# A change to a kernel

A Trainium2 kernel in raw Bass. Each change is traced through the code before it is run; then its result is given, and at the end why.

## The inputs

The reference program's inputs, by name, type and shape:

~~~text
x: float32 [2, 512, 1024]
ctx_4096: float32 [2, 1024, 1024]
L0_attn_Wqkv: float32 [1024, 768]
L0_attn_bqkv: float32 [768]
L0_attn_Wo: float32 [256, 1024]
L0_attn_bo: float32 [1024]
L0_xattn_x1_scale: float32 [1]
L0_xattn_x1_zp: float32 [1]
L0_xattn_x2_scale: float32 [1]
L0_xattn_x2_zp: float32 [1]
L0_ffn_c1_w: float32 [16, 1024]
L0_ffn_c2_w: float32 [3584, 16]
L0_ffn_w1: float32 [3584, 1024]
L0_ffn_w2t: float32 [3584, 1024]
~~~

## The kernel

This version passes the check below. Parts that the changes do not touch are left out, as marked.

~~~python
from contextlib import ExitStack
import concourse.bass as bass
from concourse import mybir
P = 128
F32 = mybir.dt.float32
F32R = mybir.dt.float32r
BF16 = mybir.dt.bfloat16
ALU = mybir.AluOpType
ACT = mybir.ActivationFunctionType
AX = mybir.AxisListType
KB = 1024
BANK = 512
U1_BANK = 5
RING = 6
EPS = 1e-5
ROUND = 12582912.0
QMAX = 255.0
CENTRE = 128.0
def job_order():
    both = lambda kind, a: [(kind, a, 0), (kind, a, 1)]
    jobs = both("T1", 0) + both("T1", 1) + both("T1", 2) + [("V", 0, 0)] + both("T1", 3) + [("V", 0, 1)]
    jobs += [("Q", 0, 0), ("Q", 0, 1)] + both("T1", 4) + [("Q", 0, 2)] + both("T1", 5)
    jobs += [("Q", 0, 3)] + both("T1", 6) + both("T1", 7)
    jobs += [("S", 0, i) for i in range(4)]
    jobs += [("Q", 1, c) for c in range(4)] + both("V", 1)
# ... lines 26 to 35 left out
    jobs += both("T3", 0) + both("T3", 1) + both("XA", 7)
    for t in range(2, 6):
        jobs += both("T3", t)
    jobs += [("U", 0)] + both("T3", 6) + both("T3", 7)
    return jobs
JOBS = job_order()
NJ = len(JOBS)
HIDDEN_0 = [(0, 0), (1, 0), (0, 1), (1, 1), (2, 0), (3, 0), (2, 1), (3, 1)]
HIDDEN = [(0, 0), (0, 1), (1, 0), (1, 1), (2, 0), (3, 0), (2, 1), (3, 1)]
CHAINS = [(0, 0, 2), (0, 2, 2), (0, 4, 4), (1, 0, 4), (1, 4, 2), (1, 6, 2), (2, 0, 4), (2, 4, 2), (2, 6, 2)]
W_ORDER = (2, 0, 1)
HI_KINDS = ("T1", "Q", "V", "PT", "O", "T3")
def nth(*job):
    return JOBS.index(job)
def last_in(b):
    return max(n for n in range(NJ) if n % RING == b)
def nth_hi(*job):
    return sum(j[0] in HI_KINDS for j in JOBS[:nth(*job)])
def nth_chain(rnd, t):
    return next(n for n, (r, first, count) in enumerate(CHAINS) if r == rnd and first <= t < first + count)
def decoder_layer(nc, x_in, ctx_in, wqkv, bqk, bv, wo, bo, s1, z1, s2, z2, c1, c2, w1, w2, out):
    D = x_in.shape[2]
    NT = x_in.shape[0]
    NB = 2
    TB = NT // NB
    KD = D // P
    HD = wqkv.shape[3]
    DC = HD // P
    RANK = c1.shape[2]
    SLOTS = P // RANK
    BLK = 64
    NG = c2.shape[0]
    GH = c2.shape[2]
    GJ = GH // P
    SB = TB * P
    SCALE = 1.0 / 16.0
    assert (D, NT, HD, GH, SB, HD ** 0.5) == (1024, 8, 256, BANK, BANK, 1 / SCALE)
    base = (nc.sbuf_base + 31) // 32 * 32
    def at(name, kb, shape, dt):
        t = nc.alloc_sbuf_tensor_at(name, shape, dt, offset=base + int(kb * KB))
        size = 2 if dt == BF16 else 4
        for d in shape[1:]:
            size *= d
        assert base + int(kb * KB) + size <= nc.sbuf_usable_end, name
        return t
    x = at("x", 0, [P, NT, D], F32)
    xT_hi = [at(f"xT_hi{b}", 32 + 32 * b, [P, KD, SB], F32R) for b in range(NB)]
    xT_lo = [at(f"xT_lo{b}", 48 + 32 * b, [P, KD, SB], F32R) for b in range(NB)]
    W_hi = at("W_hi", 96, [P, 3, KD, HD], F32R)
    W_lo = at("W_lo", 120, [P, 3, KD, HD], F32R)
    W_raw = at("W_raw", 168, [P, 3, KD, HD], F32)
    q_hi, q_lo, k_hi, k_lo, v_hi, v_lo = (
        [at(f"{n}{b}", 144 + 24 * b + 4 * i, [P, TB, HD] if n[0] == "v" else [P, DC, SB], F32R) for b in range(NB)]
        for i, n in enumerate(("q_hi", "q_lo", "k_hi", "k_lo", "v_hi", "v_lo")))
# ... lines 90 to 127 left out
    bv_b = at("bv_b", 204, [P, HD], F32)
    smalls = [205.0]
    def small(name, shape, dt):
        t = at(name, smalls[0], shape, dt)
        size = 2 if dt == BF16 else 4
        for d in shape[1:]:
            size *= d
        smalls[0] += (size + 31) // 32 * 32 / KB
        return t
    id_f = small("id_f", [P, P], F32)
    id_b = small("id_b", [P, P], BF16)
    bqk_s = small("bqk_s", [P, 2 * DC], F32)
    uncentre = small("uncentre", [P, 1], F32)
    stats = small("stats", [P, NT, 12], F32)
    eps = small("eps", [P, 1], F32)
    eps_root = small("eps_root", [P, 1], F32)
    sdev = small("sdev", [P, NT], F32)
    rinv = small("rinv", [P, NT], F32)
    rstd = small("rstd", [P, NT], F32)
    nmr = small("nmr", [P, NT], F32)
    qp = small("qp", [P, 4], F32)
    qd = small("qd", [P, 8], F32)
    inv1, inv2, s12, d1, d2, cs, rb_mul, rb_add = (qd[:, i:i + 1] for i in range(8))
    smax = small("smax", [P, NT], F32)
    nbias = small("nbias", [P, NT], F32)
    qmul = small("qmul", [P, NT], F32)
    qadd = small("qadd", [P, NT], F32)
    psum_row = small("psum_row", [P, NT], F32)
    q1_sum = small("q1_sum", [P, NT], F32)
    pinv = small("pinv", [P, NT], F32)
    rowbias = small("rowbias", [P, NT], F32)
    mslot = small("mslot", [P, 2], F32)
    bmax = small("bmax", [P, GH // BLK], F32)
    cmax = small("cmax", [P, GH // BLK], BF16)
    with ExitStack() as ctx:
        bank = [ctx.enter_context(nc.psum_tensor(f"bank{i}", [P, BANK], F32)) for i in range(8)]
        score_bank = bank[6]
        mv = score_bank[:, 0:2 * NT].rearrange("p (t m) -> p t m", m=2)
        newt, root, rstd_ps, nmr_ps = (score_bank[:, (2 + i) * NT:(3 + i) * NT] for i in range(4))
        u_bank = [bank[nth("U", 0) % RING], bank[U1_BANK]]
        q1T_bank = bank[7][:, :].bitcast(BF16)
        maskT_bank = bank[7][:, 0:BANK // 2].bitcast(BF16)
        def sem(name):
            return ctx.enter_context(nc.semaphore(name))
        x_loaded = [sem(f"x_loaded{t}") for t in range(NT)]
        W_loaded = [[sem(f"W_loaded{i}_{h}") for h in range(2)] for i in range(3)]
        bias_loaded = sem("bias_loaded")
        qp_loaded = sem("qp_loaded")
# ... lines 176 to 186 left out
        mm_done = sem("mm_done")
        hi_done = sem("hi_done")
        bank_free = sem("bank_free")
        vec = sem("vec")
        mv_done = sem("mv_done")
        eps_ready = sem("eps_ready")
        sdev_ready = sem("sdev_ready")
        rstd_ready = sem("rstd_ready")
        normed = sem("normed")
        vbias_added = sem("vbias_added")
        W_hi_done = sem("W_hi_done")
        W_lo_done = sem("W_lo_done")
        bo_added = sem("bo_added")
        nbias_ready = sem("nbias_ready")
        exp_done = sem("exp_done")
        Wo_hi_done = sem("Wo_hi_done")
        Wo_lo_done = sem("Wo_lo_done")
        ctx_scaled = sem("ctx_scaled")
        ctx_rounded = sem("ctx_rounded")
        q2_done = sem("q2_done")
        q1_rounded = sem("q1_rounded")
# ... lines 208 to 223 left out
        c2_done = sem("c2_done")
        score_done = sem("score_done")
        score_read = sem("score_read")
        pick_ready = sem("pick_ready")
        maskT_done = sem("maskT_done")
        maskT_copied = sem("maskT_copied")
        relu_masked = sem("relu_masked")
        h_hi_done = sem("h_hi_done")
        def job_bank(*job):
            return bank[nth(*job) % RING]
        PER = 2 * GJ + 2 * NT
        WSEQ = [("w1", 0), ("w1", 1), ("w2", 0), ("w2", 1), ("w1", 2), ("w2", 2), ("w1", 3), ("w2", 3)]
        NW = len(WSEQ)
        UNIT_BANK = [(0, 1, 4, 5, 2, 3)[u % 6] for u in range(2 * NT)]
        def hidden_nth(g, j, half):
            return g * PER + (NJ + hidden_pos(g, j, half))
        def unit_nth(g, u):
            return g * PER + (NJ + 2 * GJ + u)
        def hidden_pos(g, j, half):
            return (HIDDEN_0 if isinstance(g, int) and g == 0 else HIDDEN).index((j, half))
        def prev_unit_on(b):
            return max(u for u in range(2 * NT) if UNIT_BANK[u] == b)
        block = ctx.enter_context(nc.Block())
        @block.sync
        def _(sp):
            def load_x(*tiles):
                for t in tiles:
                    sp.dma_start(x[:, t, :], x_in[t]).then_inc(x_loaded[t], 16)
            def load_W(i):
                for h in range(2):
                    k = slice(h * KD // 2, (h + 1) * KD // 2)
                    sp.dma_start(W_raw[:, i, k, :], wqkv[i][:, k, :]).then_inc(W_loaded[i][h], 16)
            load_x(0, 1)
            load_W(W_ORDER[0])
            load_x(2, 3)
            for dst, src in ((bqk_s[:, :], bqk), (bv_b[:, :], bv.partition_broadcast(P)),
                             (bo_b[:, :], bo.partition_broadcast(P))):
                sp.dma_start(dst, src).then_inc(bias_loaded, 16)
            load_W(W_ORDER[1])
            load_x(4, 5)
            load_W(W_ORDER[2])
            load_x(6, 7)
            for i, src in enumerate((s1, z1, s2, z2)):
                sp.dma_start(qp[:, i:i + 1], src.partition_broadcast(P)).then_inc(qp_loaded, 16)
            sp.wait_ge(mm_done, nth("T1", 7, 1) + 1)
            for i in range(NB * KD):
                if i >= 4:
                    sp.wait_ge(q2_done, i - 3)
                sp.dma_start(ctx_slot[i % 4], ctx_in[i]).then_inc(ctx_loaded[i % 4], 16)
            def load_w(which, j, g, slot):
                src = w1 if which == "w1" else w2
                sp.dma_start(w_raw[:, slot, :], src[g * GJ + j]).then_inc(w_loaded[slot], 16)
            def load_c2(g):
                for i in range(SLOTS):
                    sp.dma_start(c2_raw[RANK * i:RANK * (i + 1), :], c2[g]).then_inc(c2_loaded, 16)
            sp.wait_ge(mm_done, nth("O", 1, 1) + 1)
            load_w(*WSEQ[0], 0, 0)
            load_w(*WSEQ[1], 0, 1)
            sp.wait_ge(mm_done, nth("WO", 7, 1) + 1)
            sp.dma_start(c1_raw[:, :, :], c1).then_inc(c1_loaded, 16)
            sp.wait_ge(q1_done, NT)
            load_c2(0)
            def group(g, last):
                if not last:
                    sp.wait_ge(c2_done, g + 1)
                    load_c2(g + 1)
                for i in range(NW - 2 if last else NW):
                    sp.wait_ge(w_lo_done, g * NW + (i + 1))
                    which, j = WSEQ[(i + 2) % NW]
                    load_w(which, j, g + 1 if i + 2 >= NW else g, i % 2)
# ... lines 294 to 303 left out
            sp.wait_ge(stored, 16 * (NT + 1))
        @block.gpsimd
        def _(pool):
            nc.gpsimd.memset(id_f[:, :], 0.0).then_inc(ident_zeroed, 1)
            pool.wait_ge(ident_zeroed, 1)
            nc.gpsimd.affine_select(out=id_f[:, :], in_=id_f[:, :], compare_op=ALU.not_equal, fill=1.0,
                                    base=0, pattern=[[-1, P]], channel_multiplier=1).then_inc(ident_ready, 1)
            for n, i in enumerate(W_ORDER):
                for h in range(2):
                    pool.wait_ge(W_hi_done, 2 * n + h + 1)
                    k = slice(h * KD // 2, (h + 1) * KD // 2)
                    nc.gpsimd.tensor_tensor(W_lo[:, i, k, :], W_raw[:, i, k, :], W_hi[:, i, k, :].bitcast(F32),
                                            ALU.subtract).then_inc(W_lo_done, 1)
            pool.wait_ge(bias_loaded, 48)
            for t in range(NT):
                pool.wait_ge(normed, t + 1)
                nc.gpsimd.tensor_tensor(x[:, t, :], x[:, t, :], bo_b[:, :], ALU.add).then_inc(bo_added, 1)
            def sum_q2(b):
                s = q2_sum[:, b, :]
                if b == 0:
                    pool.wait_ge(pairs_added, 1)
                    pool.wait_ge(Wo_lo_done, 1)
                    tiles = [pairs[:, i, :] for i in range(KD // 2)]
                else:
                    pool.wait_ge(q2_done, 2 * KD)
                    tiles = [q2[b][:, i, :] for i in range(KD)]
                add = tiles[0]
                for i in range(1, len(tiles)):
                    if i == len(tiles) - 1:
                        nc.gpsimd.tensor_tensor(s, add, tiles[i], ALU.add).then_inc(q2_summed, 1)
                    else:
                        nc.gpsimd.tensor_tensor(s, add, tiles[i], ALU.add).then_inc(summing, 1)
                        pool.wait_ge(summing, i + (KD // 2 - 2 if b else 0))
                        add = s.bitcast(F32)
            def cut_Wo():
                pool.wait_ge(Wo_hi_done, 1)
                nc.gpsimd.tensor_tensor(Wo_lo[:, :, :], Wo_raw[:, :, :], Wo_hi[:, :, :].bitcast(F32),
                                        ALU.subtract).then_inc(Wo_lo_done, 1)
            for i in range(NB * KD):
                pool.wait_ge(ctx_rounded, i + 1)
                if i == KD:
                    pool.wait_ge(mm_done, nth("Q", 1, 3) + 1)
                nc.gpsimd.tensor_scalar(q2[i // KD][:, i % KD, :], ctx_slot[i % 4], -(ROUND + CENTRE), 1.0,
                                        ALU.add, ALU.mult).then_inc(q2_done, 1)
                if i == NB * KD - 3:
                    cut_Wo()
                    sum_q2(0)
            sum_q2(1)
            def add_corr(t):
                pool.wait_ge(normed, NT + t + 1)
                pool.wait_ge(bank_free, nth("CB", t // TB, 1) + 1)
                nc.gpsimd.tensor_tensor(x[:, t, :], x[:, t, :], corr[:, t // TB, :], ALU.add).then_inc(corr_added, 1)
            def add_rowbias(t):
                pool.wait_ge(rowbias_ready, t + 1)
                pool.wait_ge(normed, 2 * NT + t + 1)
                nc.gpsimd.tensor_scalar(x[:, t, :], x[:, t, :], rowbias[:, t:t + 1], 1.0, ALU.add,
                                        ALU.mult).then_inc(rowbias_added, 1)
            for t in range(NT):
                add_corr(t)
# ... lines 363 to 365 left out
            def cut_w(g, i):
                which, j = WSEQ[i % NW]
                pool.wait_ge(w_hi_done, g * NW + (i + 1))
                hi, lo = (w1_hi[:, j % 2], w1_lo[:, j % 2]) if which == "w1" else (w2_hi[:, j], w2_lo[:, j])
                raw = w_raw[:, i % 2, :]
                if which == "w1":
                    raw = raw.rearrange("p (k m) -> p k m", k=KD)
                nc.gpsimd.tensor_tensor(lo, raw, hi.bitcast(F32), ALU.subtract).then_inc(w_lo_done, 1)
# ... lines 374 to 383 left out
        def _(act):
            def roots(rnd, t):
                n = nth_chain(rnd, t)
                s = slice(t, t + CHAINS[n][2])
                act.wait_ge(mv_done, rnd * NT + s.stop)
                nc.scalar.activation(sdev[:, s], mv[:, s, 1], ACT.Sqrt, bias=eps[:, 0:1],
                                     scale=4.0).then_inc(sdev_ready, 1)
            def norm(rnd, t):
                act.wait_ge(rstd_ready, nth_chain(rnd, t) + 1)
                if rnd == 0 and t >= 2:
                    act.wait_ge(mm_done, nth("T1", t - 2, 1) + 1)
                if rnd == 1 and t < 2:
                    act.wait_ge(q2_done, 2 * KD - 1 + t)
                if rnd == 1 and t >= 2:
                    act.wait_ge(q1_done, t - 1)
                if rnd == 2 and t >= 4:
                    act.wait_ge(mm_done, nth("T3", t - 4, 1) + 1)
                dst = xn3[t % 4][:, :] if rnd == 2 else xn[:, t % 2, :]
                mul, add = (qmul, qadd) if rnd == 1 else (rstd, nmr)
                func = ACT.Relu if rnd == 1 else ACT.Identity
                nc.scalar.activation(dst, x[:, t, :], func, bias=add[:, t:t + 1],
                                     scale=mul[:, t:t + 1]).then_inc(normed, 1)
            def hi_T(rnd, t, h):
                job = ("T1" if rnd == 0 else "T3", t, h)
                act.wait_ge(mm_done, nth(*job) + 1)
                nc.scalar.activation(
                    xT_hi[t // TB][:, 4 * h:4 * h + 4, (t % TB) * P:(t % TB + 1) * P],
                    job_bank(*job)[:, :].rearrange("p (k m) -> p k m", k=4), ACT.Copy).then_inc(hi_done, 1)
            def hi_W(i, h):
                act.wait_ge(W_loaded[i][h], 16)
                k = slice(h * KD // 2, (h + 1) * KD // 2)
                nc.scalar.activation(W_hi[:, i, k, :], W_raw[:, i, k, :], ACT.Copy).then_inc(W_hi_done, 1)
            def hi_Q(b, c):
                act.wait_ge(mm_done, nth("Q", b, c) + 1)
                if b == 0 and c == 0:
                    act.wait_ge(bias_loaded, 48)
                if b == 1 and c == 0:
                    act.wait_ge(W_lo_done, 6)
                dst = (q_hi if c < DC else k_hi)[b]
                nc.scalar.activation(dst[:, c % DC, :], job_bank("Q", b, c)[:, :], ACT.Identity,
                                     bias=bqk_s[:, c:c + 1], scale=1.0).then_inc(hi_done, 1)
            def hi_V(b, i):
                act.wait_ge(vbias_added, 2 * b + i + 1)
                nc.scalar.activation(v_hi[b][:, 2 * i:2 * i + 2, :],
                                     job_bank("V", b, i)[:, :].rearrange("p (t d) -> p t d", t=2),
                                     ACT.Copy).then_inc(hi_done, 1)
            def exp(b, i):
                n = b * TB + i
                act.wait_ge(nbias_ready, n + 1)
                if b == 0 and i == 0:
                    act.wait_ge(mm_done, nth("V", 0, 1) + 1)
                if b == 1:
                    act.wait_ge(mm_done, nth("PT", 0, i) + 1)
                nc.scalar.activation(probs[:, i, :], job_bank("S", b, i)[:, :], ACT.Exp, bias=nbias[:, n:n + 1],
                                     scale=SCALE, accum_out=psum_row[:, n:n + 1]).then_inc(exp_done, 1)
            def hi_PT(b, i):
                act.wait_ge(mm_done, nth("PT", b, i) + 1)
                nc.scalar.activation(pT_hi[:, :, i * P:(i + 1) * P],
                                     job_bank("PT", b, i)[:, :].rearrange("p (k m) -> p k m", k=TB),
                                     ACT.Copy).then_inc(hi_done, 1)
            def hi_O(b, c):
                act.wait_ge(mm_done, nth("O", b, c) + 1)
                nc.scalar.activation(oT_hi[:, c, :], job_bank("O", b, c)[:, :], ACT.Copy).then_inc(hi_done, 1)
            def scale_ctx(i):
                act.wait_ge(ctx_loaded[i % 4], 16 * (i // 4 + 1))
                nc.scalar.activation(ctx_slot[i % 4], ctx_slot[i % 4], ACT.Relu, bias=qp[:, 3:4],
                                     scale=inv2).then_inc(ctx_scaled, 1)
            def copy_q1T(t):
                act.wait_ge(q1T_done, t + 1)
                if t >= 2:
                    act.wait_ge(mm_done, nth("XA", t - 2, 1) + 1)
                nc.scalar.activation(q1T[:, t % 2, :, :], q1T_bank.rearrange("p (k m) -> p k m", k=KD),
                                     ACT.Copy).then_inc(q1T_copied, 1)
            def centre_q1(t):
                act.wait_ge(q1_rounded, t + 1)
                if t == 0:
                    act.wait_ge(uncentre_ready, 1)
                    act.wait_ge(q2_summed, 1)
                if t >= 4:
                    act.wait_ge(q1T_done, t - 3)
                nc.scalar.activation(q1[:, t % 4, :], xn[:, t % 2, :], ACT.Identity, bias=uncentre[:, 0:1], scale=1.0,
                                     accum_out=q1_sum[:, t:t + 1]).then_inc(q1_done, 1)
            def hi_w(g, i):
                which, j = WSEQ[i % NW]
                act.wait_ge(w_loaded[i % 2], g * (16 * NW // 2) + 16 * (i // 2 + 1))
                if which == "w1":
                    gg, jj = (g + i // NW, j - 2) if j >= 2 else (g + i // NW - 1, j + 2)
                    if isinstance(gg, int) and gg < 0:
                        act.wait_ge(mm_done, nth("O", 0, 1) + 1)
                    else:
                        act.wait_ge(mm_done, hidden_nth(gg, jj, 1) + 1)
# ... lines 475 to 479 left out
                if which == "w1":
                    raw = raw.rearrange("p (k m) -> p k m", k=KD)
                nc.scalar.activation(dst, raw, ACT.Copy).then_inc(w_hi_done, 1)
            def copy_maskT(g, t):
                act.wait_ge(maskT_done, g * NT + (t + 1))
                if not (isinstance(g, int) and g == 0):
                    act.wait_ge(relu_masked, g * 2 * GJ)
                nc.scalar.activation(maskT[:, :, t * P:(t + 1) * P],
                                     maskT_bank.rearrange("p (j m) -> p j m", j=GJ),
                                     ACT.Copy).then_inc(maskT_copied, 1)
            def hi_h(g, j, half):
                act.wait_ge(relu_masked, g * 2 * GJ + (hidden_pos(g, j, half) + 1))
                nc.scalar.activation(h_hi[:, j, half * SB:(half + 1) * SB], bank[2 * (j % 2) + half][:, :],
                                     ACT.Copy).then_inc(h_hi_done, 1)
            def both(f, *a):
                f(*a, 0)
                f(*a, 1)
            act.wait_ge(eps_ready, 1)
            nc.scalar.activation(eps_root[:, :], eps[:, 0:1], ACT.Sqrt)
            roots(0, 0)
            hi_W(W_ORDER[0], 0)
            norm(0, 0)
            norm(0, 1)
            hi_W(W_ORDER[0], 1)
            both(hi_T, 0, 0)
            both(hi_T, 0, 1)
            roots(0, 2)
            norm(0, 2)
            norm(0, 3)
            both(hi_T, 0, 2)
            both(hi_W, W_ORDER[1])
            hi_V(0, 0)
            both(hi_T, 0, 3)
            both(hi_W, W_ORDER[2])
            hi_V(0, 1)
            roots(0, 4)
            norm(0, 4)
            norm(0, 5)
            hi_Q(0, 0)
            hi_Q(0, 1)
# ... lines 520 to 539 left out
            hi_V(1, 1)
            act.wait_ge(mm_done, nth("V", 1, 1) + 1)
            act.dma_start(Wo_raw[:, :, :], wo).then_inc(Wo_loaded, 16)
            for i in range(TB):
                hi_PT(0, i)
            act.wait_ge(Wo_loaded, 16)
            nc.scalar.activation(Wo_hi[:, :, :], Wo_raw[:, :, :], ACT.Copy).then_inc(Wo_hi_done, 1)
            for i in range(TB):
                exp(1, i)
# ... lines 549 to 641 left out
        def _(dve):
            chained = [0]
            def link(ins, off=0):
                chained[0] += 1
                ins.then_inc(vec, 1)
                dve.wait_ge(vec, chained[0] + off)
            def free(ins):
                ins.then_inc(bank_free, 1)
            def stats_of(t, kind=None):
                for n in range(2):
                    if kind:
                        dve.wait_ge(bank_free, nth(kind, t, n) + 1)
                    ins = nc.vector.bn_stats(stats[:, t, 6 * n:6 * n + 6], x[:, t, n * BANK:(n + 1) * BANK])
                link(ins)
                nc.vector.bn_aggr(mv[:, t, :], stats[:, t, :]).then_inc(mv_done, 1)
            def norm_scale(rnd, t):
                n = nth_chain(rnd, t)
                s = slice(t, t + CHAINS[n][2])
                mean, var = mv[:, s, 0], mv[:, s, 1]
                dve.wait_ge(sdev_ready, n + 1)
                link(nc.vector.reciprocal(rinv[:, s], sdev[:, s]))
                link(nc.vector.scalar_tensor_tensor(newt[:, s], var, EPS, rinv[:, s], ALU.add, ALU.mult))
                link(nc.vector.scalar_tensor_tensor(root[:, s], sdev[:, s], 0.25, newt[:, s], ALU.mult, ALU.add))
                if rnd == 1:
                    link(nc.vector.reciprocal(rstd_ps[:, s], root[:, s]))
                    link(nc.vector.tensor_scalar(qmul[:, s], rstd_ps[:, s], inv1, None, ALU.mult))
                    link(nc.vector.scalar_tensor_tensor(nmr_ps[:, s], mean, -1.0, qmul[:, s], ALU.mult, ALU.mult))
                    nc.vector.tensor_scalar(qadd[:, s], nmr_ps[:, s], qp[:, 1:2], None,
                                            ALU.add).then_inc(rstd_ready, 1)
                else:
                    link(nc.vector.reciprocal(rstd[:, s], root[:, s]))
                    nc.vector.scalar_tensor_tensor(nmr[:, s], mean, -1.0, rstd[:, s], ALU.mult,
                                                   ALU.mult).then_inc(rstd_ready, 1)
            def lo_T(rnd, t):
                for h in range(2):
                    job = ("T1" if rnd == 0 else "T3", t, h)
                    dve.wait_ge(hi_done, nth_hi(*job) + 1)
                    k, m = slice(4 * h, 4 * h + 4), slice((t % TB) * P, (t % TB + 1) * P)
                    free(nc.vector.tensor_tensor(
                        xT_lo[t // TB][:, k, m], job_bank(*job)[:, :].rearrange("p (k m) -> p k m", k=4),
                        xT_hi[t // TB][:, k, m].bitcast(F32), ALU.subtract))
            def lo_Q(b, c):
                dve.wait_ge(hi_done, nth_hi("Q", b, c) + 1)
                hi, lo = (q_hi, q_lo) if c < DC else (k_hi, k_lo)
                free(nc.vector.scalar_tensor_tensor(
                    lo[b][:, c % DC, :], job_bank("Q", b, c)[:, :], bqk_s[:, c:c + 1],
                    hi[b][:, c % DC, :].bitcast(F32), ALU.add, ALU.subtract))
            def lo_V(b, i):
                pv = job_bank("V", b, i)[:, :].rearrange("p (t d) -> p t d", t=2)
                dve.wait_ge(mm_done, nth("V", b, i) + 1)
                nc.vector.tensor_tensor(
                    pv, pv, bv_b[:, :].rearrange("p (o d) -> p o d", o=1).to_broadcast([P, 2, HD]),
                    ALU.add).then_inc(vbias_added, 1)
                dve.wait_ge(hi_done, nth_hi("V", b, i) + 1)
                free(nc.vector.tensor_tensor(v_lo[b][:, 2 * i:2 * i + 2, :], pv,
                                             v_hi[b][:, 2 * i:2 * i + 2, :].bitcast(F32), ALU.subtract))
            def maxima(b):
                for i in range(TB):
                    n = b * TB + i
                    dve.wait_ge(mm_done, nth("S", b, i) + 1)
                    link(nc.vector.reduce_max(smax[:, n:n + 1], job_bank("S", b, i)[:, :], AX.X))
                    nc.vector.tensor_scalar(nbias[:, n:n + 1], smax[:, n:n + 1], -SCALE, None,
                                            ALU.mult).then_inc(nbias_ready, 1)
            def inverse_sums(b):
                for i in range(TB):
                    n = b * TB + i
                    dve.wait_ge(exp_done, n + 1)
                    free(nc.vector.reciprocal(pinv[:, n:n + 1], psum_row[:, n:n + 1]))
            def lo_PT(b, i):
                dve.wait_ge(hi_done, nth_hi("PT", b, i) + 1)
                m = slice(i * P, (i + 1) * P)
                free(nc.vector.tensor_tensor(pT_lo[:, :, m],
                                             job_bank("PT", b, i)[:, :].rearrange("p (k m) -> p k m", k=TB),
                                             pT_hi[:, :, m].bitcast(F32), ALU.subtract))
            def lo_O(b, c):
                dve.wait_ge(hi_done, nth_hi("O", b, c) + 1)
                free(nc.vector.tensor_tensor(oT_lo[:, c, :], job_bank("O", b, c)[:, :],
                                             oT_hi[:, c, :].bitcast(F32), ALU.subtract))
            def add_WO(t):
                dve.wait_ge(bo_added, t + 1)
                for n in range(2):
                    dve.wait_ge(mm_done, nth("WO", t, n) + 1)
                    c = slice(n * BANK, (n + 1) * BANK)
                    free(nc.vector.scalar_tensor_tensor(x[:, t, c], job_bank("WO", t, n)[:, :], pinv[:, t:t + 1],
                                                        x[:, t, c], ALU.mult, ALU.add))
            def round_ctx(i):
                r = ctx_slot[i % 4]
                dve.wait_ge(ctx_scaled, i + 1)
                nc.vector.tensor_scalar(r, r, QMAX, ROUND, ALU.min, ALU.add).then_inc(ctx_rounded, 1)
            def round_q1(t):
                r = xn[:, t % 2, :]
                dve.wait_ge(normed, NT + t + 1)
                nc.vector.tensor_scalar(r, r, QMAX, ROUND, ALU.min, ALU.add).then_inc(q1_rounded, 1)
            def copy_CB(b):
                for n in range(2):
                    dve.wait_ge(mm_done, nth("CB", b, n) + 1)
                    free(nc.vector.tensor_scalar(corr[:, b, n * BANK:(n + 1) * BANK], job_bank("CB", b, n)[:, :],
                                                 cs, None, ALU.mult))
            def row_biases():
                dve.wait_ge(q1_done, NT)
                nc.vector.tensor_scalar(rowbias[:, :], q1_sum[:, :], rb_mul, rb_add, ALU.mult,
                                        ALU.add).then_inc(rowbias_ready, NT)
            def add_XA(t):
                dve.wait_ge(corr_added, t + 1)
                for n in range(2):
                    c = slice(n * BANK, (n + 1) * BANK)
                    dve.wait_ge(mm_done, nth("XA", t, n) + 1)
                    free(nc.vector.scalar_tensor_tensor(x[:, t, c], job_bank("XA", t, n)[:, :], s12, x[:, t, c],
                                                        ALU.mult, ALU.add))
# ... lines 751 to 762 left out
            def stack_u(b):
                link(nc.vector.tensor_scalar(u_hi[:, :], u_hi[:, :], mslot[:, 0:1], None, ALU.mult))
                nc.vector.scalar_tensor_tensor(u_stack[:, b * SB:(b + 1) * SB], u_lo[:, :], mslot[:, 1:2],
                                               u_hi[:, :], ALU.mult, ALU.add).then_inc(u_stacked, 1)
            def cut_c2(g, off=0):
                dve.wait_ge(c2_loaded, g * (16 * SLOTS) + 16 * SLOTS)
                half = slice(P // 2, P)
                link(nc.vector.tensor_copy(c2_stack[:, :], c2_raw[:, :]), off)
                nc.vector.tensor_tensor(c2_stack[half, :], c2_raw[half, :], c2_stack[half, :].bitcast(F32),
                                        ALU.subtract).then_inc(c2_done, 1)
            def pick_first(g, t, off=0):
                sc = score_bank[:, :].rearrange("p (b w) -> p b w", w=BLK)
# ... lines 775 to 792 left out
            def relu_mask(g, j, half):
                pb = bank[2 * (j % 2) + half]
                dve.wait_ge(mm_done, hidden_nth(g, j, half) + 1)
                dve.wait_ge(maskT_copied, g * NT + TB * (half + 1))
                nc.vector.scalar_tensor_tensor(pb[:, :], pb[:, :], 0.0, maskT[:, j, half * SB:(half + 1) * SB],
                                               ALU.max, ALU.mult).then_inc(relu_masked, 1)
            def lo_h(g, j, half):
                dve.wait_ge(h_hi_done, g * 2 * GJ + (hidden_pos(g, j, half) + 1))
                s = slice(half * SB, (half + 1) * SB)
                free(nc.vector.tensor_tensor(h_lo[:, j, s], bank[2 * (j % 2) + half][:, :],
                                             h_hi[:, j, s].bitcast(F32), ALU.subtract))
            def add_unit(g, u):
                t, n = divmod(u, 2)
                c = slice(n * BANK, (n + 1) * BANK)
                dve.wait_ge(mm_done, unit_nth(g, u) + 1)
                if n == 0:
                    dve.wait_ge(rowbias_added, t + 1)
                free(nc.vector.tensor_tensor(x[:, t, c], bank[UNIT_BANK[u]][:, :], x[:, t, c], ALU.add))
            nc.vector.memset(eps[:, :], 4 * EPS).then_inc(eps_ready, 1)
            nc.vector.memset(uncentre[:, :], -(ROUND + CENTRE)).then_inc(uncentre_ready, 1)
            def first_stats(*tiles):
                for t in tiles:
                    dve.wait_ge(x_loaded[t], 16)
                    stats_of(t)
            first_stats(0, 1)
            norm_scale(0, 0)
            first_stats(2, 3)
            lo_T(0, 0)
            norm_scale(0, 2)
            lo_T(0, 1)
            dve.wait_ge(bias_loaded, 48)
            lo_T(0, 2)
            lo_V(0, 0)
            lo_T(0, 3)
            first_stats(4, 5, 6, 7)
            lo_V(0, 1)
            norm_scale(0, 4)
            lo_Q(0, 0)
            lo_Q(0, 1)
            lo_T(0, 4)
            lo_Q(0, 2)
# ... lines 834 to 844 left out
            link(nc.vector.tensor_tensor(rb_mul, s12, d2, ALU.mult))
            nc.vector.scalar_tensor_tensor(rb_add, rb_mul, float(D), d1, ALU.mult, ALU.mult).then_inc(qp_ready, 1)
            maxima(0)
            inverse_sums(0)
            dve.wait_ge(ident_ready, 1)
            nc.vector.tensor_copy(id_b[:, :], id_f[:, :]).then_inc(id_b_ready, 1)
            slots = id_f[:, :].rearrange("p (a s c) -> p s a c", a=SLOTS // 2, s=2)
            for s in range(2):
# ... lines 853 to 862 left out
            lo_V(1, 1)
            nc.vector.tensor_scalar(ones_r[:, :], id_f[:, :], 0.0, 1.0, ALU.mult, ALU.add).then_inc(ones_r_ready, 1)
            for i in range(TB):
                lo_PT(0, i)
            maxima(1)
            dve.wait_ge(q2_done, KD)
            nc.vector.tensor_tensor(pairs[:, :, :], q2[0][:, 0:KD // 2, :], q2[0][:, KD // 2:KD, :],
                                    ALU.add).then_inc(pairs_added, 1)
            inverse_sums(1)
            lo_O(0, 0)
# ... lines 873 to 978 left out
        def _(pe):
            def take_bank(*job):
                n = nth(*job)
                if n >= RING:
                    pe.wait_ge(bank_free, n - RING + 1)
            def made(*job):
                pe.wait_ge(bank_free, nth(*job) + 1)
            def split_mm(dst, pairs, between=lambda n: None):
                for n, ((ah, al), (bh, bl)) in enumerate(pairs):
                    between(n)
                    nc.tensor.matmul(dst, ah, bh, start=n == 0, stop=False)
                    nc.tensor.matmul(dst, ah, bl, start=False, stop=False)
                    last = nc.tensor.matmul(dst, al, bh, start=False, stop=n == len(pairs) - 1)
                return last
            def transpose_norm(rnd, t):
                pe.wait_ge(normed, rnd * NT + t + 1)
                for h in range(2):
                    job = ("T1" if rnd == 0 else "T3", t, h)
                    take_bank(*job)
                    for k in range(4):
                        c = slice((4 * h + k) * P, (4 * h + k + 1) * P)
                        src = xn3[t % 4][:, c] if rnd == 2 else xn[:, t % 2, c]
                        last = nc.tensor.transpose(job_bank(*job)[:, k * P:(k + 1) * P], src, id_f[:, :])
                    last.then_inc(mm_done, 1)
            def project_qk(b, c):
                take_bank("Q", b, c)
                if b == 0:
                    pe.wait_ge(W_lo_done, 2 * W_ORDER.index(c // DC) + 2)
                m = slice((c % DC) * P, (c % DC + 1) * P)
                split_mm(job_bank("Q", b, c)[:, :],
                         [((W_hi[:, c // DC, k, m], W_lo[:, c // DC, k, m]), (xT_hi[b][:, k, :], xT_lo[b][:, k, :]))
                          for k in range(KD)]).then_inc(mm_done, 1)
            def project_v(b, i, halfway=lambda: None):
                take_bank("V", b, i)
                def second_half(n):
                    if n == KD // 2:
                        pe.wait_ge(W_lo_done, 2)
                for s in range(2):
                    if s == 1:
                        halfway()
                    if b == 0:
                        pe.wait_ge(W_lo_done, 1)
                        made("T1", 2 * i + s, 1)
                    m = slice((2 * i + s) * P, (2 * i + s + 1) * P)
                    last = split_mm(job_bank("V", b, i)[:, s * HD:(s + 1) * HD],
                                    [((xT_hi[b][:, k, m], xT_lo[b][:, k, m]), (W_hi[:, 2, k, :], W_lo[:, 2, k, :]))
                                     for k in range(KD)], second_half)
                last.then_inc(mm_done, 1)
            def scores(b, i):
                take_bank("S", b, i)
                if i == 0:
                    made("Q", b, 3)
                m = slice(i * P, (i + 1) * P)
                split_mm(job_bank("S", b, i)[:, :],
                         [((q_hi[b][:, c, m], q_lo[b][:, c, m]), (k_hi[b][:, c, :], k_lo[b][:, c, :]))
                          for c in range(DC)]).then_inc(mm_done, 1)
            def transpose_probs(b, i):
                take_bank("PT", b, i)
                pe.wait_ge(exp_done, b * TB + i + 1)
                for k in range(TB):
                    last = nc.tensor.transpose(job_bank("PT", b, i)[:, k * P:(k + 1) * P],
                                               probs[:, i, k * P:(k + 1) * P], id_f[:, :])
                last.then_inc(mm_done, 1)
            def mix_values(b, c):
                take_bank("O", b, c)
                if c == 0:
                    made("PT", b, TB - 1)
                m = slice(c * P, (c + 1) * P)
                split_mm(job_bank("O", b, c)[:, :],
                         [((v_hi[b][:, k, m], v_lo[b][:, k, m]), (pT_hi[:, k, :], pT_lo[:, k, :]))
                          for k in range(TB)]).then_inc(mm_done, 1)
# ... lines 1050 to 1061 left out
            def column_sums(b):
                pe.wait_ge(ones_r_ready, 1)
                pe.wait_ge(q2_summed, b + 1)
                for n in range(2):
                    take_bank("CB", b, n)
                    nc.tensor.matmul(job_bank("CB", b, n)[:, :], ones_r[:, :], q2_sum[:, b, n * BANK:(n + 1) * BANK],
                                     start=True, stop=True).then_inc(mm_done, 1)
            def transpose_q1(t):
                pe.wait_ge(q1_done, t + 1)
                if t > 0:
                    pe.wait_ge(q1T_copied, t)
                for k in range(KD):
                    last = nc.tensor.transpose(q1T_bank[:, k * P:(k + 1) * P], q1[:, t % 4, k * P:(k + 1) * P],
                                               id_b[:, :])
                last.then_inc(q1T_done, 1)
# ... lines 1077 to 1106 left out
            def score_tile(g, t):
                if t == 0:
                    pe.wait_ge(c2_done, g + 1)
                if isinstance(g, int) and g == 0:
                    if t == 0:
                        pe.wait_ge(u_stacked, 1)
                    else:
                        pe.wait_ge(score_read, t)
                    if t == TB:
                        pe.wait_ge(u_stacked, 2)
                else:
                    pe.wait_ge(score_read, g * NT + t)
                nc.tensor.matmul(score_bank[:, :], u_stack[:, t * P:(t + 1) * P], c2_stack[:, :],
                                 start=True, stop=True).then_inc(score_done, 1)
            def transpose_pick(g, t):
                pe.wait_ge(pick_ready, g * NT + (t + 1))
                if isinstance(g, int) and g == 0:
                    if t > 0:
                        pe.wait_ge(maskT_copied, t)
                else:
                    pe.wait_ge(maskT_copied, g * NT + t)
                for j in range(GJ):
                    last = nc.tensor.transpose(maskT_bank[:, j * P:(j + 1) * P], pick[:, j * P:(j + 1) * P], id_b[:, :])
                last.then_inc(maskT_done, 1)
            def hidden(g, j, half, between=lambda n: None):
# ... lines 1132 to 1139 left out
                pairs = [((w1_hi[:, j % 2, k, :], w1_lo[:, j % 2, k, :]), (xT_hi[half][:, k, :], xT_lo[half][:, k, :]))
                         for k in range(KD)]
                split_mm(bank[b][:, :], pairs, between).then_inc(mm_done, 1)
            def unit_part(u, js):
                t, n = divmod(u, 2)
# ... lines 1145 to 1151 left out
            def take_unit_bank(g, u):
                if u >= 6:
                    pe.wait_ge(bank_free, unit_nth(g, u - 6) + 1)
                elif UNIT_BANK[u] < 4:
                    b = UNIT_BANK[u]
                    pe.wait_ge(bank_free, hidden_nth(g, GJ - 2 + b // 2, b % 2) + 1)
# ... lines 1158 to 1172 left out
                    if u % 2 == 0 and not last_group:
                        score_tile(g + 1, u // 2 - 1)
                        transpose_pick(g + 1, u // 2 - 2)
                    take_unit_bank(g, u)
                    unit_part(u, range(GJ)).then_inc(mm_done, 1)
                if not last_group:
                    score_tile(g + 1, NT - 1)
                    transpose_pick(g + 1, NT - 2)
            pe.wait_ge(ident_ready, 1)
            transpose_norm(0, 0)
            transpose_norm(0, 1)
            project_v(0, 0, lambda: transpose_norm(0, 2))
            transpose_norm(0, 3)
            project_v(0, 1)
            project_qk(0, 0)
            project_qk(0, 1)
            transpose_norm(0, 4)
            project_qk(0, 2)
            transpose_norm(0, 5)
            project_qk(0, 3)
            transpose_norm(0, 6)
# ... lines 1194 to 1233 left out
            def masks_in(steps):
                def between(n):
                    if n in steps:
                        picked, scored = steps[n]
                        if picked is not None:
                            transpose_pick(0, picked)
                        if scored is not None:
                            score_tile(0, scored)
                return between
# ... lines 1243 to 1258 left out
def kernel(x, ctx_4096, L0_attn_Wqkv, L0_attn_bqkv, L0_attn_Wo, L0_attn_bo, L0_xattn_x1_scale, L0_xattn_x1_zp,
# ... lines 1260 to 1265 left out
    B, S, D = x.shape
    HD = D // 4
# ... lines 1268 to 1287 left out
    args = [nc.dram_tensor(n, a.shape, mybir.dt.from_np(a.dtype), kind="ExternalInput").ap() for n, a in arrays.items()]
    out = nc.dram_tensor("out", (nt, P, D), F32, kind="ExternalOutput").ap()
# ... lines 1290 to 1293 left out
~~~

## The check

Each version is built for the chip and then run in the instruction-level simulator with its race detector on. The run must end, and the outputs must be finite and agree with the reference within bounds. A version can fail by a data race, a semaphore race, a deadlock, NaN or inf, wrong values, a read of memory that it has not written, or a refusal by the build. The simulator fills memory that was never written with NaN and refuses most reads of bytes that still belong to an earlier tile.

## Change 1, to the kernel above

~~~diff
--- before.py
+++ after.py
@@ -13,6 +13,7 @@
 U1_BANK = 5
 RING = 6
 EPS = 1e-5
+WARM = 44
 ROUND = 12582912.0
 QMAX = 255.0
 CENTRE = 128.0
@@ -42,7 +43,7 @@
 NJ = len(JOBS)
 HIDDEN_0 = [(0, 0), (1, 0), (0, 1), (1, 1), (2, 0), (3, 0), (2, 1), (3, 1)]
 HIDDEN = [(0, 0), (0, 1), (1, 0), (1, 1), (2, 0), (3, 0), (2, 1), (3, 1)]
-CHAINS = [(0, 0, 2), (0, 2, 2), (0, 4, 4), (1, 0, 4), (1, 4, 2), (1, 6, 2), (2, 0, 4), (2, 4, 2), (2, 6, 2)]
+CHAINS = [(0, 0, 1), (0, 1, 1), (0, 2, 1), (0, 3, 1), (0, 4, 4), (1, 0, 4), (1, 4, 2), (1, 6, 2), (2, 0, 4), (2, 4, 2), (2, 6, 2)]
 W_ORDER = (2, 0, 1)
 HI_KINDS = ("T1", "Q", "V", "PT", "O", "T3")
 def nth(*job):
@@ -195,6 +196,7 @@
         normed = sem("normed")
         vbias_added = sem("vbias_added")
         W_hi_done = sem("W_hi_done")
+        V_hi_done = sem("V_hi_done")
         W_lo_done = sem("W_lo_done")
         bo_added = sem("bo_added")
         nbias_ready = sem("nbias_ready")
@@ -230,7 +232,7 @@
         relu_masked = sem("relu_masked")
         h_hi_done = sem("h_hi_done")
         def job_bank(*job):
-            return bank[nth(*job) % RING]
+            return bank[7 if job == ("V", 0, 0) else nth(*job) % RING]
         PER = 2 * GJ + 2 * NT
         WSEQ = [("w1", 0), ("w1", 1), ("w2", 0), ("w2", 1), ("w1", 2), ("w2", 2), ("w1", 3), ("w2", 3)]
         NW = len(WSEQ)
@@ -249,19 +251,19 @@
             def load_x(*tiles):
                 for t in tiles:
                     sp.dma_start(x[:, t, :], x_in[t]).then_inc(x_loaded[t], 16)
-            def load_W(i):
-                for h in range(2):
+            def load_W(i, *halves):
+                for h in halves:
                     k = slice(h * KD // 2, (h + 1) * KD // 2)
                     sp.dma_start(W_raw[:, i, k, :], wqkv[i][:, k, :]).then_inc(W_loaded[i][h], 16)
             load_x(0, 1)
-            load_W(W_ORDER[0])
+            load_W(W_ORDER[0], 0, 1)
             load_x(2, 3)
+            load_W(W_ORDER[1], 0, 1)
             for dst, src in ((bqk_s[:, :], bqk), (bv_b[:, :], bv.partition_broadcast(P)),
                              (bo_b[:, :], bo.partition_broadcast(P))):
                 sp.dma_start(dst, src).then_inc(bias_loaded, 16)
-            load_W(W_ORDER[1])
             load_x(4, 5)
-            load_W(W_ORDER[2])
+            load_W(W_ORDER[2], 0, 1)
             load_x(6, 7)
             for i, src in enumerate((s1, z1, s2, z2)):
                 sp.dma_start(qp[:, i:i + 1], src.partition_broadcast(P)).then_inc(qp_loaded, 16)
@@ -310,7 +312,10 @@
                                     base=0, pattern=[[-1, P]], channel_multiplier=1).then_inc(ident_ready, 1)
             for n, i in enumerate(W_ORDER):
                 for h in range(2):
-                    pool.wait_ge(W_hi_done, 2 * n + h + 1)
+                    if (n, h) == (0, 0):
+                        pool.wait_ge(V_hi_done, 1)
+                    else:
+                        pool.wait_ge(W_hi_done, 2 * n + h)
                     k = slice(h * KD // 2, (h + 1) * KD // 2)
                     nc.gpsimd.tensor_tensor(W_lo[:, i, k, :], W_raw[:, i, k, :], W_hi[:, i, k, :].bitcast(F32),
                                             ALU.subtract).then_inc(W_lo_done, 1)
@@ -497,17 +502,19 @@
             act.wait_ge(eps_ready, 1)
             nc.scalar.activation(eps_root[:, :], eps[:, 0:1], ACT.Sqrt)
             roots(0, 0)
-            hi_W(W_ORDER[0], 0)
+            roots(0, 1)
             norm(0, 0)
             norm(0, 1)
+            both(hi_T, 0, 0)
             hi_W(W_ORDER[0], 1)
-            both(hi_T, 0, 0)
             both(hi_T, 0, 1)
             roots(0, 2)
+            hi_W(W_ORDER[1], 0)
             norm(0, 2)
+            hi_W(W_ORDER[1], 1)
+            both(hi_T, 0, 2)
+            roots(0, 3)
             norm(0, 3)
-            both(hi_T, 0, 2)
-            both(hi_W, W_ORDER[1])
             hi_V(0, 0)
             both(hi_T, 0, 3)
             both(hi_W, W_ORDER[2])
@@ -816,12 +823,18 @@
                     stats_of(t)
             first_stats(0, 1)
             norm_scale(0, 0)
-            first_stats(2, 3)
+            norm_scale(0, 1)
+            dve.wait_ge(W_loaded[W_ORDER[0]][0], 16)
+            nc.vector.tensor_copy(W_hi[:, W_ORDER[0], 0:KD // 2, :],
+                                  W_raw[:, W_ORDER[0], 0:KD // 2, :]).then_inc(V_hi_done, 1)
+            first_stats(2)
             lo_T(0, 0)
+            lo_T(0, 1)
             norm_scale(0, 2)
-            lo_T(0, 1)
+            first_stats(3)
+            lo_T(0, 2)
+            norm_scale(0, 3)
             dve.wait_ge(bias_loaded, 48)
-            lo_T(0, 2)
             lo_V(0, 0)
             lo_T(0, 3)
             first_stats(4, 5, 6, 7)
@@ -1000,6 +1013,31 @@
                         src = xn3[t % 4][:, c] if rnd == 2 else xn[:, t % 2, c]
                         last = nc.tensor.transpose(job_bank(*job)[:, k * P:(k + 1) * P], src, id_f[:, :])
                     last.then_inc(mm_done, 1)
+            def first_values(between):
+                take_bank("V", 0, 0)
+                out = [job_bank("V", 0, 0)[:, s * HD:(s + 1) * HD] for s in range(2)]
+                for s in range(2):
+                    m = slice(s * P, (s + 1) * P)
+                    pe.wait_ge(hi_done, nth_hi("T1", s, 1) + 1)
+                    for k in range(KD):
+                        if s == 0 and k == 0:
+                            pe.wait_ge(V_hi_done, 1)
+                        if s == 0 and k == KD // 2:
+                            pe.wait_ge(W_hi_done, 1)
+                        nc.tensor.matmul(out[s], xT_hi[0][:, k, m], W_hi[:, 2, k, :], start=k == 0, stop=False)
+                    made("T1", s, 1)
+                    for k in range(KD):
+                        nc.tensor.matmul(out[s], xT_lo[0][:, k, m], W_hi[:, 2, k, :], start=False, stop=False)
+                for s in range(2):
+                    m = slice(s * P, (s + 1) * P)
+                    for k in range(KD):
+                        if s == 0 and k % (KD // 2) == 0:
+                            pe.wait_ge(W_lo_done, 2 * k // KD + 1)
+                        last = nc.tensor.matmul(out[s], xT_hi[0][:, k, m], W_lo[:, 2, k, :], start=False,
+                                                stop=k == KD - 1)
+                    if s == 0:
+                        between()
+                last.then_inc(mm_done, 1)
             def project_qk(b, c):
                 take_bank("Q", b, c)
                 if b == 0:
@@ -1179,9 +1217,11 @@
                     score_tile(g + 1, NT - 1)
                     transpose_pick(g + 1, NT - 2)
             pe.wait_ge(ident_ready, 1)
+            for i in range(WARM):
+                nc.tensor.transpose(bank[7][:, (i % 4) * P:(i % 4 + 1) * P], id_f[:, :], id_f[:, :])
             transpose_norm(0, 0)
             transpose_norm(0, 1)
-            project_v(0, 0, lambda: transpose_norm(0, 2))
+            first_values(lambda: transpose_norm(0, 2))
             transpose_norm(0, 3)
             project_v(0, 1)
             project_qk(0, 0)
~~~

### Trace

1. The hunks in order.
   - `WARM = 44` is a new constant.
   - `CHAINS` splits (0,0,2) and (0,2,2) into four one-tile chains.
   - `V_hi_done` is a new semaphore.
   - `job_bank` sends ("V",0,0) to bank 7.
   - SP: `load_W` takes halves, and the second matrix is loaded before the biases.
   - Pool: waits on `V_hi_done`, then on `W_hi_done` at `2 * n + h`.
   - ACT: `roots` per tile. `hi_W(W_ORDER[0], 0)` is gone, and `hi_T`, `hi_W` and `norm` are reordered.
   - DVE: per-tile `norm_scale`, a `tensor_copy` into `W_hi`, and a reordering of `lo_T` and `first_stats`.
   - PE: new `first_values`, 44 transposes into bank 7, and the call that replaces `project_v(0, 0, ...)`.

2. Chain indices. Does every count still meet its wait? For round 0, `nth_chain` gives 0, 1, 2, 3 for tiles 0 to 3, and 4 for tiles 4 to 7. DVE calls `norm_scale` for 0, 1, 2, 3, 4 in that order, and ACT calls `roots` in the same order. `norm(0, 3)` waits for `rstd_ready` 4, which the fourth `norm_scale` gives. Later rounds shift by 2 on both sides, because both take n from `nth_chain`. `link` counts its own `vec` increments in `chained`, so the additional links carry through. The counts agree.

3. `W_hi` halves. Matrix 2 half 0 is written by DVE after `dve.wait_ge(W_loaded[W_ORDER[0]][0], 16)`, with the increment on the copy itself. Pool item (0,0) waits for `V_hi_done` 1. Items (0,1), (1,0), (1,1), (2,0), (2,1) wait for `W_hi_done` 1 to 5, and ACT now issues five `hi_W` calls in the order half 1 of matrix 2, then matrices 0 and 1. PE waits for `V_hi_done` at k=0 and for `W_hi_done` 1 at k=4 before its first reads. The copy from F32 to F32R is of the same kind as the `c2_stack` copy, and SBUF is a legal place for both of its operands. No byte is read early.

4. Bank 7. The job numbers are T1 tiles 0 to 2 on 0 to 5, V(0,0) on 6, T1 tile 3 on 7 and 8, and V(0,1) on 9. The warm-up transposes write bank 7 on PE only, after `ident_ready`, and nothing reads them. The same engine writes V there later, and the skill's tensor-engine page says that MATMULs start and complete in program order. DVE and ACT touch the bank only after `mm_done` 7 and `vbias_added` 1. The next visible user is `transpose_q1`, far down PE's stream. PE passes `take_bank` for job 12 first, which needs `bank_free` 7, the free of V(0,0). Bank 0's next user, job 12, follows that same wait. No tenant overlaps.

5. Can the reordered engines lock?
   - ACT reaches `norm(0, 1)` with `mv_done` 2 and `rstd_ready` 2, both of which DVE supplies before any bank work.
   - PE runs T1 tiles 0 and 1, giving `mm_done` 4. ACT's four `hi_T` passes give `hi_done` 4, and DVE's `lo_T` for 0 and 1 gives `bank_free` 4.
   - `first_values` asks for `hi_done` 2 and `bank_free` 2 at s=0, then 4 and 4 at s=1, then for `W_lo_done` 1 and 2. Pool's first two items supply these without V.
   - Its `between()` needs `normed` 3. `norm_scale(0, 2)` follows `lo_T(0, 1)` and needs only ACT's `roots(0, 2)`. The transposes then make `mm_done` 6.
   - ACT `hi_T(0, 2)` gives `hi_done` 6, DVE `lo_T(0, 2)` gives `bank_free` 6, and `roots(0, 3)`, `norm_scale(0, 3)` and `norm(0, 3)` follow.
   - V then gives `mm_done` 7, and `lo_V` and `hi_V` meet through `vbias_added` 1 and `hi_done` 7.

   Each wait has a producer ahead of it, and the increments arrive in job order. This prefix runs on.

6. Bank 6, per-tile statistics. `roots(0, 0)` reads `mv[:, 0, 1]` in bank 6 once `mv_done` is 1. DVE goes on to tile 1, whose `bn_aggr` writes `mv[:, 1, :]` in the same bank. `roots(0, 1)` starts at `mv_done` 2. Meanwhile DVE, holding `sdev_ready` 1, takes the reciprocal and then writes `newt` in bank 6. Does anything order these pairs? Before the change one `roots` waited for both tiles, and `norm_scale` waited for that `roots`. Now no wait keeps `roots(0, 1)` away from the `newt` write. The bytes are disjoint, but the skill's PSUM page says that ScalarE and VectorE on one bank and quadrant at the same time collide, even on disjoint columns. This is a possible bank conflict, and it depends on timing and on how the detector treats disjoint bytes. It stays open as a hazard.

7. The accumulation in `first_values`. Both outputs lie in bank 7: `out[0]` is columns 0 to 255 and `out[1]` is columns 256 to 511, all 128 partitions. The order issued is:
   - s=0, high-high with `start=k == 0`: k=0 clears the bank's bits and writes `out[0]`, and k=1 to 7 add. The eight low-high matmuls also add. `out[0]` now holds two of the three terms.
   - s=1, k=0 with `start=True` on `out[1]`. Which bits does it clear? The skill's PSUM page gives the zero region as the whole 2 KiB bank over the quadrants written. The bits of columns 0 to 255 are therefore cleared too, with the data kept. `out[1]` then gathers its sixteen matmuls.
   - Second loop, s=0, k=0: `nc.tensor.matmul(out[s], xT_hi[0][:, k, m], W_lo[:, 2, k, :], start=False` finds clear bits at columns 0 to 255 and overwrites. k=1 to 7 then add.

   `out[0]` ends as `xT_hi * W_lo` alone, and the main product of token tile 0 is gone. For s=1 no later start comes before its third term, so `out[1]` is complete.

8. Was this already so before? In `project_v`, `split_mm` finished all 24 matmuls of s=0 before s=1's `start=True`. Clearing finished columns harms nothing, since nothing adds to them afterwards. The new form returns to `out[0]` after the clear, and that is the difference. The transposes of `between()` go to banks 4 and 5 and do not matter here.

9. Effect. `lo_V(0, 0)` adds the bias, and the rows of `v_hi[0]` and `v_lo[0]` for tokens 0 to 127 hold roughly the bias plus a rounding residue. `mix_values(0, c)` uses them for every query of block 0, and the result reaches x through WO. Everything stays finite. The loss is of the size of the values themselves, well past rounding error.

10. Weighing. By the PSUM page's bits, the partial sum is lost on every schedule. The bank 6 overlap would be met earlier, but it needs coincident accesses or a detector that orders by bank. Deadlock, early reads and illegal operands found no support in the printed lines. The forecast is a run that finishes with finite but wrong outputs, because the second `start=True` in bank 7 makes the first tile's last term overwrite its sum. A bank conflict report on bank 6 is the runner-up.

Verdict before the run: it gives wrong values (chance of passing: 6 in 100).

### Result

The version failed with a data race.

~~~text
PsumBankConflict: PSUM bank conflict (core 0): DVE WRITE(bank6) and the earlier Activation READ(bank6) both use PSUM bank 6, partitions 0-31, and nothing orders them: the earlier instruction is Activation instruction #2 and engine DVE is only synchronized with Activation instructions through #0.
Prior Instruction I-528 : ACT Activation wait:S[mv_done]>=1 out=[dt.float32@sdev_118_set:[[8, 128], [1, 1]]] in=[dt.float32@bank6_set+1:[[512, 128], [2, 1]], dt.float32@eps_116_set:[[1, 128], [1, 1]], 4, 0] func=ActivationFunctionType.Sqrt  update:S[sdev_ready]++1
Current Instruction I-1047 : DVE BNStatsAggregate wait:S[vec]>=2 out=[dt.float32@bank6_set+2:[[512, 128], [1, 2]]] in=[dt.float32@stats_115_set+12:[[96, 128], [1, 12]]]  update:S[mv_done]++1
~~~

## Trying a fix

Step 6 found it: the `bn_aggr` of `first_stats(0, 1)`'s second tile (I-1047) is unordered with `roots(0, 0)`'s bank 6 read (I-528). `norm_scale(0, 0)`, which waits for `sdev_ready`, must precede tile 1's statistics. Step 7's second `start=True` in bank 7 is mended too.

~~~diff
--- before.py
+++ after.py
@@ -822,6 +822,7 @@
                     dve.wait_ge(x_loaded[t], 16)
                     stats_of(t)
-            first_stats(0, 1)
+            first_stats(0)
             norm_scale(0, 0)
+            first_stats(1)
             norm_scale(0, 1)
             dve.wait_ge(W_loaded[W_ORDER[0]][0], 16)
@@ -1025,5 +1026,6 @@
                         if s == 0 and k == KD // 2:
                             pe.wait_ge(W_hi_done, 1)
-                        nc.tensor.matmul(out[s], xT_hi[0][:, k, m], W_hi[:, 2, k, :], start=k == 0, stop=False)
+                        nc.tensor.matmul(out[s], xT_hi[0][:, k, m], W_hi[:, 2, k, :], start=s == 0 and k == 0,
+                                         stop=False)
                     made("T1", s, 1)
                     for k in range(KD):
~~~

DVE now waits for each Sqrt before it touches bank 6 again, and `mv_done` 2 follows all of tile 0's chain, so both directions are ordered and no wait forms a circle. In bank 7 the one clear covers both halves: `out[1]` overwrites on its first matmul, and `out[0]` keeps its sum. Counts stay the same. What remains is a hidden user of bank 7 or a chain count in left-out lines; both look unlikely. Chance of passing: 86 in 100.

The patched version stopped with an error in the simulator.

~~~text
RuntimeError: I-2273: start=False matmul into bank7 outside an open accumulation group in that PSUM bank (none started, already stopped, or the data belongs to another group): missing start=True?
~~~

### A second try, on top of the first

No bank 6 conflict is reported any more, so the statistics repair holds as far as the run went. The first patch fell short in bank 7. I-2273 is likely the k=0 matmul of s=1 into `out[1]` in the second s loop: the patched `start=s == 0 and k == 0` leaves only one start, and the `stop=k == KD - 1` of s=0 comes before it ("already stopped"). The `has_written` bits would allow that form, but the check refuses this `start=False` matmul as outside an open group. With `start=k == 0` restored, the second start clears the bits of `out[0]`, so `out[0]` must have had all 24 matmuls by then. Merging the two s loops supplies this: the high-high, low-high and high-low terms of one half are issued and stopped before the next half starts, as `project_v` did. `first_values`, its separate waits and bank 7 stay.

~~~diff
--- before.py
+++ after.py
@@ -1026,11 +1026,8 @@
                         if s == 0 and k == KD // 2:
                             pe.wait_ge(W_hi_done, 1)
-                        nc.tensor.matmul(out[s], xT_hi[0][:, k, m], W_hi[:, 2, k, :], start=s == 0 and k == 0,
-                                         stop=False)
+                        nc.tensor.matmul(out[s], xT_hi[0][:, k, m], W_hi[:, 2, k, :], start=k == 0, stop=False)
                     made("T1", s, 1)
                     for k in range(KD):
                         nc.tensor.matmul(out[s], xT_lo[0][:, k, m], W_hi[:, 2, k, :], start=False, stop=False)
-                for s in range(2):
-                    m = slice(s * P, (s + 1) * P)
                     for k in range(KD):
                         if s == 0 and k % (KD // 2) == 0:
~~~

Each half now opens, fills and stops its group before the other starts, so no sum is overwritten and no matmul lacks its group. The earlier wait for `W_lo_done` 2 needs only `W_hi_done` 1, which ACT reaches after T1 tile 0, so it closes no circle. `between()` still needs only `normed` 3, and the job order holds. The remaining risk is a later fault in left-out lines that both stops hid. Chance of passing: 90 in 100.

The patched version passed the check.

The last run confirms that both patches together satisfy the check. The first alone stopped with the error above, the second was not run alone, and the patched version was not run on a chip. The patch cures both faults. It gives up overlapping tile 1's statistics with `roots(0, 0)`, and issuing both tiles' other products before the `W_lo` terms. The last forecast's "needs only `W_hi_done` 1" is false: Pool first passes `pool.wait_ge(V_hi_done, 1)`, which DVE supplies without PE.

## Why change 1 failed

The rule is in the message and the PSUM page: two engines may not use one bank and quadrant unordered, even at different columns. In the passing kernel `(0, 0, 2)` made `roots` wait for `mv_done` 2, after both aggregates, and DVE then waited for `sdev_ready` before it touched bank 6 again.

The second fault has its rule on the same page: a start clears the bits of the whole bank over the quadrants written, so a group that is still to be added to loses its sum. `project_v` was safe because each half was finished before the next start. Dropping the second start fits those bits, but with `out[0]` stopped before `out[1]`'s `W_lo` terms the check refused a `start=False` matmul as outside an open group. The passing patch meets both the bits and the check by finishing the halves one after the other, each with its own start.

A chip is exposed too: the PSUM page measures a ScalarE read against a VectorE write as `PSUM_COLLISION`, disjoint columns included. Whether these two instructions would coincide there is not run.

The trace in hindsight. Step 6 named the aggregate's write beside `roots(0, 0)`, but turned to `roots(0, 1)` against `newt` and ended with "depends on timing and on how the detector treats disjoint bytes". That second pair is unordered too, but it comes later. The PSUM page already says that disjoint bytes do not help. The detector objects to missing order, so coincidence is not needed.

Step 10 repeated "needs coincident accesses" and so ranked the earlier conflict below the lost sum, although it had itself placed bank 6 first.

Steps 7 to 9 describe a second fault that the PSUM page supports. The failing run stopped before showing it, and both tries changed the lines at fault, so the wrong values themselves were never seen. The patched version removes the cause by finishing `out[0]` before the second start.

The counts in steps 2 to 5 hold.

To carry over. When a chain of tiles is split so that one engine starts reading a PSUM bank earlier, check every later access by the other engine to that bank, at any column, for a wait on that read. A missing order found there counts as certain under a race detector and ranks by how early it is met. When matmuls of two groups in one bank and quadrant are reordered, finish the first group before the second one's start.
